# A change to a kernel

A Trainium2 kernel in raw Bass. Each change is traced through the code before it is run; then its result is given, and at the end why.

## The kernel

This version passes the check below. Parts that the changes do not touch are left out, as marked.

~~~python
import concourse.bass as bass
from concourse import mybir
from contextlib import ExitStack
P = 128
class Steps:
    def __init__(self, engine, sem):
        self.engine, self.sem, self.value, self.offset = engine, sem, 0, 0
    def mark(self, instruction):
        self.value += 1
        instruction.then_inc(self.sem, 1)
    def wait(self):
        self.engine.wait_ge(self.sem, self.value + self.offset)
    def wait_but_last(self):
        self.engine.wait_ge(self.sem, self.value + self.offset - 1)
    def done(self, instruction):
        self.mark(instruction)
        self.wait()
# ... lines 18 to 22 left out
def gnn_moe_kernel(nc, x, src, dst, edge_weight, W, bias, W_gat, att_src, att_dst, b_gat,
                   ln_gamma, ln_beta, W1, b1, W2, b2, edge_index, out):
    F32, I32, F16, BF16 = mybir.dt.float32, mybir.dt.int32, mybir.dt.float16, mybir.dt.bfloat16
    ALU, ACT, AX = mybir.AluOpType, mybir.ActivationFunctionType, mybir.AxisListType.X
    ds = bass.ds
    N, D = x.shape
    KD = D // P
    NT = -(-N // P)
    N_LAST = N - (NT - 1) * P
    NP_ = NT * P
    E1 = src.shape[0]
    G = 26
    NG = -(-E1 // (P * G))
# ... lines 36 to 42 left out
    PAIRS = G // 2
    U = 8
# ... lines 45 to 47 left out
    EX, _, HID = W1.shape
    KH = HID // P
    HEADS = att_src.shape[0]
    CH = HEADS * EX
    ROW = CH + 2 * HEADS
# ... lines 53 to 58 left out
    CG = -(-C2T // NG)
# ... lines 60 to 69 left out
    NS = CH + HEADS
    GAT_BLOCKS = (47, 47, 47, 47, 75)
    GAT_W = max(GAT_BLOCKS)
# ... lines 73 to 78 stand in the diff
    assert NT % T5 == 0 and P * C2E == E2 and HID % P == 0 and L <= P and C1 == C1_FULL + 1 and 0 < E1_TAIL < P
    LN_EPS = 1e-5
    BIG = 1e30
    MIDDLE = float(NP_ // 2)
    NO_CHUNK = 4096.0
    GROUPS4 = -(-NT // 4)
    BLK = 512
    TB = BLK // P
    NBLK = NT // TB
    assert NT == NBLK * TB + 1 and NP_ // 2 <= 2048
    ctx = ExitStack()
    with ctx:
        def sb(name, shape, dt=F32):
            return ctx.enter_context(nc.sbuf_tensor(name, shape, dt))
        def sem(name):
            return ctx.enter_context(nc.semaphore(name))
# ... lines 95 to 98 left out
        y_dram = nc.dram_tensor("expert_rows", [NP_, EX, D], F32, kind="Internal").ap()
        xs = sb("xs", [P, NT, D])
        big_t = sb("big_t", [P, KD * NP_])
        big_w = sb("big_w", [P, 2 * EX * KD * HID])
        big_h = sb("big_h", [P, 2 * KH * BLK])
        big_g = sb("big_g", [P, max(C2G * ROW, (C2T + 1) * NT)])
        big_y = sb("big_y", [P, 2 * TB * D])
        REGION = 4 * K1 + 9 * C1
        region = sb("region", [P, REGION])
        def part(place, start, shape, dt=F32):
            n = 1
            for s in shape:
                n *= s
            words = n if dt in (F32, I32) else -(-n // 2)
            assert start + words <= place.shape[1], (place.shape, start, shape)
            v = place[:, start:start + words]
            if dt is not F32:
                v = v.bitcast(dt)
            if len(shape) == 2:
                v = v.rearrange("p (a b) -> p a b", b=shape[1])
            elif len(shape) == 3:
                v = v.rearrange("p (a b c) -> p a b c", b=shape[1], c=shape[2])
            return v, start + words
        xT, _ = part(big_t, 0, [KD, NP_])
        ind1, n_ = part(big_t, 0, [NT, C1], F16)
        r5, n_ = part(big_t, n_, [T5, C1], F16)
        rows2, n_ = part(big_t, 0, [2, U2, 2 * P], F16)
        rows2 = rows2.rearrange("p s u (v e) -> p s u v e", v=2)
        olT0, n_ = part(big_t, n_, [U2, P])
        rsel, n_ = part(big_t, n_, [U2, NT])
        same, n_ = part(big_t, n_, [U2, P], F16)
        ocol, n_ = part(big_t, 0, [U2, C2], F16)
        olane2, n_ = part(big_t, n_, [U2, P], F16)
        oval2, n_ = part(big_t, n_, [U2, P], F16)
        W1_sb, n_ = part(big_w, 0, [KD, EX, HID])
        W2_sb, _ = part(big_w, n_, [EX, KH, D])
        cum1, _ = part(big_w, 0, [NT, C1], F16)
        OH, n_ = part(big_w, 0, [C2T, NT], BF16)
        CT, n_ = part(big_w, n_, [C2T, NT], BF16)
        TK = C2T // 3
        key_rows, _ = part(big_w, n_, [3, 2 * P], F16)
        key_rows = key_rows.rearrange("p b (v e) -> p b v e", v=2)[0:TK, :, :, :]
        h_ff, _ = part(big_h, 0, [2, KH, BLK])
        olane, _ = part(big_h, 0, [2, PAIRS * P * 2], BF16)
        olane = olane.rearrange("p s (h l e) -> p s h l e", h=PAIRS, e=2)
        GT, _ = part(big_g, 0, [C2G, ROW])
        ochunk, n_ = part(big_g, 0, [PAIRS, L * 2], BF16)
# ... lines 146 to 149 left out
        PT, _ = part(big_g, 0, [C2T + 1, NT])
        wt1, n_ = part(big_g, 3 * NT * NG, [C1])
        odd1, n_ = part(big_g, n_, [C1])
        loc1, n_ = part(big_g, n_, [C1], I32)
        low1, n_ = part(big_g, n_, [C1], I32)
        col1, n_ = part(big_g, n_, [C1], I32)
        mid1, n_ = part(big_g, n_, [C1], I32)
        y_sb, _ = part(big_y, 0, [2, TB * D])
        y_sb = y_sb.rearrange("p s (t d) -> p s t d", d=D)
        h_out, _ = part(big_y, 0, [T5, D])
        olT = (olT0, part(big_y, 0, [U2, P])[0])
        idx_s, n_ = part(region, 0, [K1], I32)
        w_s, n_ = part(region, n_, [K1])
        loc_s, n_ = part(region, n_, [K1])
        pack_i, n_ = part(region, n_, [K1], I32)
        n_sorting = n_
        lane1, n_ = part(region, n_, [C1], F16)
        chunk1, n_ = part(region, n_, [C1], F16)
        pay16, n_ = part(region, n_, [PARTS, C1], BF16)
        n_ranked = n_
        dst1, n_ = part(region, n_, [C1], I32)
        tile1, n_ = part(region, n_, [C1])
        n_tiled = n_
        src1, n_ = part(region, n_, [C1], I32)
        place1, n_ = part(region, n_, [C1])
        tmp1, n_ = part(region, n_, [C1], I32)
        lo2, n_ = part(region, n_ranked, [C2T])
        hi2, n_ = part(region, n_, [C2T])
        assert n_ <= n_tiled
        val2, n_ = part(region, n_, [C2T + LOOPS * U2])
        pos2, n_ = part(region, n_sorting, [C2T])
        lane2, n_ = part(region, n_, [C2T + LOOPS * U2])
        col2, n_ = part(region, n_, [C2T + LOOPS * U2])
        tmp2, n_ = part(region, n_, [C2T])
        tmp2i, n_ = part(region, n_, [C2T], I32)
        ad_e, n_ = part(region, 0, [HEADS, GAT_W + 1])
        m_e, n_ = part(region, n_, [HEADS, GAT_W + 1])
        e_e, n_ = part(region, n_, [HEADS, GAT_W])
        s_e, n_ = part(region, n_, [HEADS, GAT_W])
        ex_e, n_ = part(region, n_, [2 * HEADS, GAT_W])
        keep, n_ = part(region, n_, [C2])
        drop_f, n_ = part(region, n_, [C2])
        before, n_ = part(region, n_, [NT, P], BF16)
        x_in, n_ = part(region, n_, [3, P])
        x_max, n_ = part(region, n_, [P + 1])
        x_sum, n_ = part(region, n_, [P + 1])
        x_exp, n_ = part(region, n_, [2, P])
        x_val, n_ = part(region, n_, [P])
        x_in, x_exp = x_in[0:NS, :, :], x_exp[0:NS, :, :]
        x_max, x_sum, x_val = x_max[0:NS, :], x_sum[0:NS, :], x_val[0:NS, :]
        ident = sb("ident", [P, P])
# ... lines 201 to 205 left out
        first_g, _ = part(big_h, 0, [NT, NG])
        bias_b = sb("bias_b", [P, D])
        w_sb = sb("w_sb", [P, KD, D])
        wgat_sb = sb("wgat_sb", [P, KD, ROW])
# ... lines 210 to 216 stand in the diff
        xn = sb("xn", [P, T5, D])
        xnT = sb("xnT", [P, T5, KD, P])
        bucket = sb("bucket", [P, 6, NT])
        bucket_i = sb("bucket_i", [P, NT], I32)
# ... lines 221 to 228 left out
        stats, _ = part(rank2, 0, [NT, 6])
# ... lines 230 to 237 left out
        msgs, n_ = part(big_m, 0, [U, D])
        S1, _ = part(big_m, n_, [U, P])
        cnt = [part(big_m, i * NT * NG, [NT, NG])[0] for i in range(6)]
        cnt_i, _ = part(big_m, 6 * NT * NG, [NT, NG], I32)
        ol1, _ = part(big_m, 0, [2, CG, P], BF16)
# ... lines 243 to 251 left out
        first_i = sb("first_i", [P, 1], I32)
        first_row = sb("first_row", [P, ROW])
        carry_to = sb("carry_to", [P, NT])
        flag_any = sb("flag_any", [P, 4])
        key_tile, _ = part(starts, 0, [C2], I32)
        node_sums, n_ = part(big_m, 0, [NT, ROW])
        agg, n_ = part(big_m, n_, [NT, CH])
        agg2, n_ = part(big_m, n_, [NT, CH])
        node_carry, n_ = part(big_m, n_, [NT, COLS])
        node_exp, n_ = part(big_m, n_, [NT, 3 * HEADS])
        to_node, _ = part(big_w, 4 * EX * D, [NT, P])
        sc4 = sb("sc4", [P, EX, NT])
# ... lines 264 to 273 stand in the diff
        before_p, counts_p = (bank[b][:, 0:NT * NG] for b in (5, 6))
        turned = bank[5][0:L, 0:PARTS * P // 2].bitcast(BF16)
        moved = [bank[b][:, 0:K1] for b in (1, 2, 6, 7)]
        def turned_a(t):
            return bank[t % 2][:, 0:D]
        def projected_a(t):
            return bank[2 + t % 2][:, 0:D]
        def turned_b(t):
# ... lines 282 to 287 stand in the diff
            return bank[(0, 1, 4, 5)[u % AGG]][:, 0:D]
        names = """ld_src ld_dst ld_wt ld_x ld_w ld_keys ld_ffw pads_set consts dve_step pool_step
            counts_ready counts_mm ends_ready ends_mm geq_ready geq_mm rank_rows rank_mm
            sums_a squares_a scale_a var_a std_a xn_ready_a xn_T_a xnT_copied_a proj_mm_a proj_taken_a
# ... lines 292 to 296 left out
            keys_T keys_T_copied key_rows_sent olT_squares olT_ready ranked r_mm r_used
            lanes_ready lane_squares lane_hots perm_ready perm_scaled perm_used perm_mm perm_taken
            table_sent before_ready first_mm first_copied first_ready
# ... lines 300 to 313 stand in the diff
        @block.sync
        def _(sp):
            sp.wait_ge(S["pads_set"], 1)
            for place, array, landed in ((src1, src, "ld_src"), (dst1, dst, "ld_dst"), (wt1, edge_weight, "ld_wt")):
                sp.dma_start(place[:, 0:C1_FULL], array[0:P * C1_FULL].rearrange("(p c) -> p c", c=C1_FULL)).then_inc(S[landed], 16)
                with nc.allow_non_contiguous_dma(reason="the last few edges, one to a partition"):
                    sp.dma_start(place[0:E1_TAIL, C1_FULL:C1], array[P * C1_FULL:E1].rearrange("(p c) -> p c", c=1)).then_inc(S[landed], 16)
            sp.dma_start(key2[:, NT:C2], edge_index[1, :].rearrange("(p c) -> p c", c=C2E)).then_inc(S["ld_keys"], 16)
            sp.dma_start(src2[:, NT:C2], edge_index[0, :].rearrange("(p c) -> p c", c=C2E)).then_inc(S["ld_keys"], 16)
            sp.dma_start(w_sb[:, :, :], W.rearrange("(k p) n -> p k n", p=P)).then_inc(S["ld_w"], 16)
            sp.dma_start(wgat_sb[:, :, 0:CH], W_gat.rearrange("(k p) n -> p k n", p=P)).then_inc(S["ld_w"], 16)
            sp.dma_start(bias_b[:, :], bias.unsqueeze(0).to_broadcast([P, D])).then_inc(S["ld_w"], 16)
            for i, v in enumerate((att_src, att_dst)):
                sp.dma_start(att_b[:, i, :], v.rearrange("h e -> (h e)").unsqueeze(0).to_broadcast([P, CH])).then_inc(S["ld_w"], 16)
            for i, v in enumerate((ln_gamma, ln_beta, b_gat)):
                sp.dma_start(gam_b[:, i, :], v.unsqueeze(0).to_broadcast([P, CH])).then_inc(S["ld_w"], 16)
# ... lines 330 to 336 stand in the diff
            sp.wait_ge(S["keys_T_copied"], 6)
            sp.dma_start(rows_dram.rearrange("(b c) v e -> c b v e", b=3), key_rows[:, :, :, :]).then_inc(S["key_rows_sent"], 16)
            sp.wait_ge(S["key_rows_sent"], 16)
            sp.wait_ge(S["moved_mm"], 2 + NG)
            def load_rows(k, side):
                sp.dma_start(rows2[:, side, :, :, :], rows_dram[ds(k * U2, U2), :, :].unsqueeze(0).to_broadcast([P, U2, 2, P])
# ... lines 343 to 345 left out
            with sp.Fori(1, T2 // 2) as i:
                for side in range(2):
                    sp.wait_ge(S["ranked"], i * 2 + side - 1)
                    sp.wait_ge(S["olT_ready"], i * 2 + side - 1)
                    load_rows(i * 2 + side, side)
            sp.wait_ge(S["perm_taken"], 1)
            for e in range(EX):
                sp.dma_start(W1_sb[:, :, e, :], W1[e, :, :].rearrange("(k p) n -> p k n", p=P)).then_inc(S["ld_ffw"], 16)
                sp.dma_start(W2_sb[:, e, :, :], W2[e, :, :].rearrange("(k p) n -> p k n", p=P)).then_inc(S["ld_ffw"], 16)
            sp.wait_ge(S["proj_taken_b"], NT)
            sp.dma_start(gat_dram.rearrange("(t p) r -> p t r", p=P), GT[:, 0:NT, :]).then_inc(S["table_sent"], 16)
            def store_y(tile0, tiles, e, nth):
# ... lines 358 to 364 stand in the diff
                store_y(NBLK * TB, 1, e, NBLK * EX + e + 1)
# ... lines 366 to 386 stand in the diff
            pool.nop().then_inc(S["pads_set"], 1)
            steps.mark(pool.memset(ident[:, :], 0.0))
# ... lines 389 to 397 left out
            steps.wait()
            steps.mark(pool.memset(first_g[:, :, 0:1], 0.0))
            steps.mark(pool.affine_select(out=ident[:, :], in_=ident[:, :], compare_op=ALU.not_equal, fill=1.0, base=0,
# ... lines 401 to 405 left out
            steps.wait()
            steps.mark(pool.tensor_copy(ident16[:, :], ident[:, :]))
            steps.mark(pool.tensor_copy(ident_h[:, :], ident[:, :]))
            steps.done(pool.memset(tri16[:, :], 1.0))
# ... lines 410 to 416 stand in the diff
            pool.wait_ge(S["ranks_done"], 1)
            pool.wait_ge(S["ld_keys"], 32)
            steps.done(pool.memset(val2, 0.0))
            steps.mark(pool.tensor_scalar(val2[:, 0:C2], src2[:, :], MIDDLE, None, ALU.subtract))
            steps.mark(pool.memset(val2[:, C2T:C2T + NT], 1.0))
            steps.wait()
# ... lines 423 to 425 left out
            def gather_all(count, slots, rows, numbers, table, free, landed):
                for k in range(count):
                    pool.wait_ge(free, k + 1)
                    pool.indirect_dma_start(rows[:, k % slots, :], None, table,
                                            bass.IndirectOffsetOnAxis(ap=numbers[:, k:k + 1], axis=0)).then_inc(landed[k % slots], 16)
# ... lines 431 to 434 left out
            for k in range(C2):
# ... lines 436 to 439 left out
                pool.indirect_dma_start(GT[:, k, :], None, gat_dram,
                                        bass.IndirectOffsetOnAxis(ap=src_sorted[:, k:k + 1], axis=0)).then_inc(gat_in[sum(k >= end for end in ENDS)], 16)
            sums_rows = sums_dram.rearrange("(p c) r -> p c r", p=P)
            for k, end in enumerate(ENDS):
                begin = ENDS[k - 1] if k else 0
                pool.wait_ge(S["sums_ready"], k + 1)
                pool.dma_start(sums_rows[:, begin:end, :].rearrange("p c r -> p (c r)"),
                               GT[:, begin:end, :].rearrange("p c r -> p (c r)")).then_inc(S["sums_sent"], 16)
            pool.wait_ge(S["sums_sent"], 16 * len(ENDS))
# ... lines 449 to 451 left out
        def ln_a_act(act):
            act.wait_ge(S["ld_x"], 32)
            for t in range(NT):
                if t >= T5:
                    act.wait_ge(S["sums_a"], t - T5 + 1)
                nc.scalar.activation(xn[:, t % T5, :], xs[:, t, :], ACT.Copy, accum_out=mv[:, t, 0:1]).then_inc(S["sums_a"], 1)
            act.wait_ge(S["sums_a"], NT)
            nc.scalar.activation(bucket[:, 5, :], mv[:, :, 0], ACT.Copy, scale=-1.0 / D).then_inc(S["sums_a"], 1)
# ... lines 460 to 467 left out
            def apply(t):
                if t >= T5:
                    act.wait_ge(S["xn_T_a"], t - T5 + 1)
                nc.scalar.activation(xn[:, t % T5, :], xs[:, t, :], ACT.Identity, scale=rstd[:, 3, t:t + 1],
                                     bias=mv[:, t, 0:1]).then_inc(S["xn_ready_a"], 1)
            def copy(t):
                act.wait_ge(S["xn_T_a"], t + 1)
# ... lines 475 to 478 left out
            def take(t):
# ... lines 480 to 482 left out
                nc.scalar.activation(h_out[:, t % T5, :], projected_a(t), ACT.Copy).then_inc(S["proj_taken_a"], 1)
# ... lines 484 to 491 left out
        def ln_b_act(act):
# ... lines 493 to 497 left out
            def take(t):
                act.wait_ge(S["proj_mm_b"], t + 1)
                nc.scalar.activation(GT[:, t, :], projected_b(t), ACT.Copy).then_inc(S["proj_taken_b"], 1)
# ... lines 501 to 513 left out
        def _(act):
            act.wait_ge(S["pads_set"], 1)
            act.dma_start(xs[:, 0:NT - 1, :], x[0:(NT - 1) * P, :].rearrange("(t p) d -> p t d", p=P)).then_inc(S["ld_x"], 16)
            act.dma_start(xs[0:N_LAST, NT - 1, :], x[(NT - 1) * P:N, :]).then_inc(S["ld_x"], 16)
# ... lines 518 to 520 left out
            act.nop().then_inc(S["up_free"], KH)
            act.nop().then_inc(S["down_taken"], TB)
            ln_a_act(act)
            for n in range(6):
                act.wait_ge(S["keys_T"], n + 1)
                nc.scalar.activation(key_rows[:, n // 2, n % 2, :], bank[n % 4][0:TK, 0:P], ACT.Copy).then_inc(S["keys_T_copied"], 1)
            act.wait_ge(S["keys_ready"], 1)
            act.wait_ge(S["ranks_done"], 1)
            def group_leaves(g, side):
                act.wait_ge(S["hots_used"], g + 3)
                act.wait_ge(S["group_T_mm"], g + 1)
                nc.scalar.activation(group_sb[:, :, :], bank[3 + side][:, 0:PARTS * L].rearrange("p (v l) -> p v l", v=PARTS),
                                     ACT.Copy).then_inc(S["group_copied"], 1)
            def counts_leave(g):
                act.wait_ge(S["cnt_mm"], g + 2)
                nc.scalar.activation(CT[:, ds(g * CG, CG), :], bank[0][:, 0:CG * NT].rearrange("p (u t) -> p u t", u=CG),
                                     ACT.Copy).then_inc(S["cnt_copied"], 1)
            def group_T_leaves(g):
                act.wait_ge(S["group_T_mm"], g + 2)
                act.wait_ge(S["moved_mm"], g + 2)
                nc.scalar.activation(group_T[:, :, :], turned.rearrange("p (v l) -> p v l", v=PARTS),
                                     ACT.Copy).then_inc(S["group_T_copied"], 1)
# ... lines 543 to 546 left out
            def sort_turn(g, side, first=False):
# ... lines 548 to 553 left out
                nc.scalar.activation(ol1[:, side, :, :], ol1[:, side, :, :], ACT.Relu, scale=-2.0, bias=ones[:, 0:1]).then_inc(S["ol_ready"], 1)
# ... lines 555 to 568 left out
            def row_hots(i, side):
# ... lines 570 to 572 left out
                nc.scalar.activation(olT[side], rows2[:, side, :, 0, :], ACT.Square, scale=-1.0, bias=iota_p[:, 0:1]).then_inc(S["olT_squares"], 1)
                act.wait_ge(S["olT_squares"], k + 1)
                nc.scalar.activation(olT[side], olT[side], ACT.Relu, scale=-2.0, bias=ones[:, 0:1]).then_inc(S["olT_ready"], 1)
            for u in range(T5):
                act.wait_ge(h_sent[u], 16 * (NT // T5))
            def dest_hots(k):
# ... lines 579 to 585 left out
                nc.scalar.activation(S1[:, DU:U, :], S1[:, DU:U, :], ACT.Relu, scale=-2.0, bias=ones[:, 0:1]).then_inc(S["act_relu"], 1)
# ... lines 587 to 601 left out
            with act.Fori(0, T2 + LOOPS) as i:
# ... lines 603 to 607 left out
                nc.scalar.activation(olane2, olane2, ACT.Relu, scale=-2.0, bias=ones[:, 0:1]).then_inc(S["lane_hots"], 1)
# ... lines 609 to 615 left out
            def hidden(tokens, e, up_before, down_before):
                act.wait_ge(S["down_mm"], 2 * TB + down_before)
# ... lines 618 to 621 left out
            def rows(tiles, e, down_before, stored_before):
                if stored_before is not None:
                    act.wait_ge(y_stored[e % 2], stored_before)
                for t in range(tiles):
                    act.wait_ge(S["down_mm"], 2 * TB + down_before + (t + 1))
                    nc.scalar.activation(y_sb[:, e % 2, t, :], bank[4 + t][:, 0:D], ACT.Copy).then_inc(S["down_taken"], 1)
                act.wait_ge(S["down_taken"], TB + down_before + tiles)
# ... lines 629 to 632 left out
            def block_act(i, first):
                for e in range(EX + 1):
                    if e < EX:
                        hidden(BLK, e, (i * EX + e) * KH, (i * EX + (e - 1)) * TB)
# ... lines 637 to 643 stand in the diff
                exponentials(i, ex_e[:, :, 0:GAT_BLOCKS[0]])
            block_act(NBLK - 1, False)
            all_before = NBLK * EX * TB
            for e in range(EX + 1):
                if e < EX:
                    hidden(P, e, (NBLK * EX + e) * KH, all_before - TB if e == 0 else all_before + e - 1)
                if e:
                    rows(1, e - 1, all_before + e - 1, (NBLK * (EX // 2) + (e - 1) // 2) * 16)
            for k in range(NBLK - 2, len(ENDS)):
                exponentials(k + 1, ex_e[:, :, 0:ENDS[k] - ENDS[k - 1]])
            exponentials(len(ENDS) + 1, x_exp)
            for n, tiles in enumerate((range(0, 20), range(20, NT))):
                act.wait_ge(S["carry_mm"], n + 1)
                nc.scalar.activation(node_carry[:, tiles[0]:tiles[-1] + 1, :],
                                     bank[n][:, 0:len(tiles) * COLS].rearrange("p (t c) -> p t c", c=COLS), ACT.Copy).then_inc(S["carry_copied"], 1)
            exponentials(len(ENDS) + 2, node_exp[:, :, 0:2 * HEADS])
            act.wait_ge(S["var_c"], 1)
# ... lines 661 to 672 stand in the diff
                if t >= 2:
                    pe.wait_ge(S["xnT_copied_a"], t - 1)
                for k in range(KD):
                    last = nc.tensor.transpose(turned_a(t)[:, k * P:(k + 1) * P], xn[:, t % T5, k * P:(k + 1) * P], ident[:, :])
                last.then_inc(S["xn_T_a"], 1)
            def project(t):
# ... lines 679 to 681 left out
                for k in range(KD):
                    last = nc.tensor.matmul(projected_a(t), xnT[:, t % T5, k, :], w_sb[:, k, :], start=(k == 0), stop=(k == KD - 1))
# ... lines 684 to 691 left out
            def transpose(t):
                pe.wait_ge(S["xn_ready_b"], t + 1)
                if t >= 4:
                    pe.wait_ge(S["xT_done"], t - 3)
                for k in range(KD):
                    last = nc.tensor.transpose(turned_b(t)[:, k * P:(k + 1) * P], xn[:, t % T5, k * P:(k + 1) * P], ident[:, :])
                last.then_inc(S["xn_T_b"], 1)
# ... lines 699 to 712 left out
        def _(pe):
# ... lines 714 to 720 left out
            pe.nop().then_inc(S["down_mm"], 2 * TB)
# ... lines 722 to 725 left out
            pe.wait_ge(S["counts_ready"], 1)
            flat = cnt[0][:, :, :].rearrange("p b g -> p (b g)")
            nc.tensor.matmul(before_p, tri[:, :], flat, start=True, stop=True)
# ... lines 729 to 735 stand in the diff
            pe.wait_ge(S["keys_ready"], 1)
            for n in range(6):
                if n >= 4:
                    pe.wait_ge(S["keys_T_copied"], n - 3)
                nc.tensor.transpose(bank[n % 4][0:TK, 0:P],
                                    (lo2, keyc2)[n % 2][:, n // 2 * TK:(n // 2 + 1) * TK], ident[:, :]).then_inc(S["keys_T"], 1)
# ... lines 742 to 844 left out
            def up(tokens, e, off, up_before):
                for j in range(KH):
# ... lines 847 to 851 left out
            def down(tiles, e, up_before, taken):
                pe.wait_ge(S["up_free"], up_before + 2 * KH)
# ... lines 854 to 861 stand in the diff
                last = nc.tensor.matmul(bank[4][:, 0:1], before[:, t, :], ones16[:, :], start=(t == 0), stop=(t == NT - 1))
            last.then_inc(S["first_mm"], 1)
            pe.wait_ge(S["first_copied"], 1)
            nc.tensor.matmul(bank[5][0:P - 1, 0:1], ident[:, 1:P], first_f[:, 0:1], start=True, stop=True).then_inc(S["first_mm"], 1)
# ... lines 866 to 871 stand in the diff
                        up(BLK, e, i * BLK, (i * EX + e) * KH)
                    if e:
                        down(TB, e - 1, (i * EX + (e - 1)) * KH, (i * EX + (e - 1)) * TB + 1)
            with pe.Fori(0, NBLK) as i:
                block_pe(i)
            for e in range(EX + 1):
                if e < EX:
                    up(P, e, NBLK * BLK, (NBLK * EX + e) * KH)
                if e:
                    m = NBLK * EX
                    down(1, e - 1, (m + e - 1) * KH, m * TB + 1 if e == 1 else TB + m * TB + e - 1)
            pe.wait_ge(S["down_taken"], TB + NBLK * EX * TB + EX)
            pe.wait_ge(S["cols_ready"], 1)
            for n in range(3):
                last = nc.tensor.transpose(bank[6][0:NS, n * P:(n + 1) * P], edge_cols[:, n, :], ident[:, :])
            last.then_inc(S["cols_T"], 1)
            pe.wait_ge(S["across_ready"], 1)
            nc.tensor.transpose(bank[7][:, 0:NS], x_max[:, 0:P], ident[0:NS, 0:NS])
            nc.tensor.transpose(bank[7][:, NS:2 * NS], x_sum[:, 0:P], ident[0:NS, 0:NS]).then_inc(S["across_T"], 1)
            pe.wait_ge(S["carried"], 1)
            pe.wait_ge(S["to_node_ready"], NT)
            for n, tiles in enumerate((range(0, 20), range(20, NT))):
                for t in tiles:
# ... lines 895 to 916 stand in the diff
            V = nc.vector
            dve.nop().then_inc(S["agg_free"], AGG)
# ... lines 919 to 924 left out
            steps.done(V.tensor_single_scalar(tmp1, src1, 7, ALU.logical_shift_right))
# ... lines 926 to 945 left out
            for first in range(0, NT, T5):
                for b in range(first, first + T5):
                    indicate(b)
                steps.wait()
# ... lines 950 to 954 left out
            steps.wait()
# ... lines 956 to 969 left out
            steps.wait()
# ... lines 971 to 980 left out
            steps.wait()
# ... lines 982 to 1004 left out
            steps.wait()
# ... lines 1006 to 1051 left out
            steps.wait()
# ... lines 1053 to 1057 left out
            def hots_turn(g, side):
# ... lines 1059 to 1076 left out
                V.tensor_tensor(OH[:, g * CG:(g + 1) * CG, :], iota16[:, 0:NT].unsqueeze(1).to_broadcast([P, CG, NT]),
                                hi2[:, g * CG:(g + 1) * CG].unsqueeze(2).to_broadcast([P, CG, NT]), ALU.is_equal).then_inc(S["tile_hots_ready"], 1)
# ... lines 1079 to 1089 left out
            steps.wait()
# ... lines 1091 to 1100 left out
            def sum_chunk(turn, tiles, u, made=U):
                dve.wait_ge(S["slots_free"], U + turn * U + (u + 1))
                dve.wait_ge(S["agg_free"], AGG + turn * U + u)
                acc = xs[:, ds(tiles[u], 1), :].rearrange("p a d -> p (a d)")
                V.tensor_tensor(acc, acc, agg_bank(u), ALU.add).then_inc(S["agg_free"], 1)
                if u < made:
# ... lines 1107 to 1113 stand in the diff
            dve.wait_ge(S["bias_added"], NT)
            for u in range(U):
                sum_chunk(0, tiles, u)
# ... lines 1117 to 1119 left out
            steps.done(V.tensor_tensor(base2, bucket[:, 3, :], bucket[:, 2, :], ALU.subtract))
            steps.done(V.tensor_tensor(base2, base2, bank[2][:, 0:NT], ALU.add))
            steps.done(V.tensor_tensor(bucket[:, 4, :], base2, tot2, ALU.add))
            steps.done(V.tensor_scalar(endpos[:, :], bucket[:, 4, :], 1.0, None, ALU.subtract))
            wide = gate[:, :, :].rearrange("p e t -> p (e t)")[:, 0:KD * CH].rearrange("p (k c) -> p k c", k=KD)
            for a in range(2):
# ... lines 1126 to 1131 stand in the diff
                for u in range(U):
                    sum_chunk(turn, tiles, u, DU if turn + 1 == RANK_0 else U)
                    for t in range((turn - 1) * U + u, NT, (COUNT_TURNS - 1) * U):
                        steps.mark(V.tensor_tensor_scan(PT[:, 1:C2T + 1, t], ones[:, 0:1].to_broadcast([P, C2T]), CT[:, :, t],
                                                        bucket[:, 1, t:t + 1], ALU.mult, ALU.add))
            steps.wait()
# ... lines 1138 to 1177 left out
            steps.wait()
# ... lines 1179 to 1198 left out
            for n, tiles in enumerate(LN_PARTS):
# ... lines 1200 to 1202 left out
                steps.wait()
                for t in tiles:
                    steps.mark(V.bn_aggr(mv[:, t, :], stats[:, t, :]))
                steps.wait()
# ... lines 1207 to 1234 left out
            def gat_block(k):
                c0, c1 = ENDS[k - 1] if k else 0, ENDS[k]
                w = c1 - c0
                dve.wait_ge(gat_in[k], 16 * w)
# ... lines 1239 to 1247 left out
                steps.wait()
# ... lines 1249 to 1252 left out
                steps.wait()
# ... lines 1254 to 1261 left out
                rows = GT[:, c0:c1, 0:CH].rearrange("p c (h e) -> p c h e", e=EX)
# ... lines 1263 to 1265 left out
                steps.wait()
# ... lines 1267 to 1270 left out
                steps.wait()
# ... lines 1272 to 1283 left out
            dve.wait_ge(S["cols_T"], 1)
# ... lines 1285 to 1290 left out
            dve.wait_ge(S["down_mm"], 2 * TB + EX * (NBLK * TB + 1))
            for t in range(NT):
                V.tensor_scalar(to_node[:, t, :], iota_k[:, 0:P], carry_to[:, t:t + 1], None, ALU.is_equal).then_inc(S["to_node_ready"], 1)
            dve.wait_ge(S["exp_out"], len(ENDS) + 1)
# ... lines 1295 to 1300 left out
            dve.nop().then_inc(S["carried"], 1)
# ... lines 1302 to 1311 left out
            dve.wait_ge(S["exp_out"], len(ENDS) + 2)
            for v, first, scale in ((node_sums, 0, node_exp[:, :, 0:HEADS]), (node_carry, HEADS, node_exp[:, :, HEADS:2 * HEADS])):
                rows = v[:, :, first:first + CH].rearrange("p t (h e) -> p t h e", e=EX)
                steps.mark(V.tensor_tensor(rows, rows, scale.unsqueeze(3).to_broadcast([P, NT, HEADS, EX]), ALU.mult))
                steps.mark(V.tensor_tensor(v[:, :, first + CH:first + NS], v[:, :, first + CH:first + NS], scale, ALU.mult))
            steps.wait()
# ... lines 1318 to 1344 left out
            for a in range(EX):
                for b in range(a + 1, EX):
                    steps.done(V.tensor_tensor(pair[:, 0, :], sc4[:, a, :], sc4[:, b, :], ALU.is_ge))
                    steps.mark(V.tensor_tensor(rank4[:, b, :], rank4[:, b, :], pair[:, 0, :], ALU.add))
                    steps.mark(V.scalar_tensor_tensor(rank4[:, a, :], rank4[:, a, :], 1.0, pair[:, 0, :], ALU.add, ALU.subtract))
                    steps.wait()
# ... lines 1351 to 1353 left out
            steps.done(V.tensor_tensor(gate[:, :, :], sc4[:, :, :], pair[:, 1, :].unsqueeze(1).to_broadcast([P, EX, NT]), ALU.subtract))
            dve.nop().then_inc(S["wexp_in"], 1)
            dve.wait_ge(S["wexp_out"], 1)
            steps.done(V.tensor_tensor(gate[:, :, :], gate[:, :, :], rank4[:, :, :], ALU.mult))
            steps.done(V.tensor_reduce(pair[:, 2, :], gate[:, :, :].rearrange("p e t -> p t e"), AX, ALU.add))
# ... lines 1359 to 1385 stand in the diff
def kernel(**inputs):
    import numpy as _np
    import concourse.bacc as _bacc
# ... lines 1389 to 1400 left out
~~~

## The check

Each version is built for the chip and then run in the instruction-level simulator with its race detector on. The run must end, and the outputs must be finite and agree with the reference within bounds. A version can fail by a data race, a semaphore race, a deadlock, NaN or inf, wrong values, a read of memory that it has not written, or a refusal by the build. The simulator fills memory that was never written with NaN and refuses most reads of bytes that still belong to an earlier tile.

## Change 1, to the kernel above

~~~diff
--- before.py
+++ after.py
@@ -73,6 +73,10 @@
     ENDS = [sum(GAT_BLOCKS[:k + 1]) for k in range(len(GAT_BLOCKS))] + [C2]
     COLS = 1 + HEADS + CH + HEADS
     FIRST_AT = 40
+    Y_EARLY, Y_GT, DIAGS = 1, 7, 4
+    PE_TILES = [t for t in range(1, NT, 2)]
+    DVE_TILES = [t for t in range(NT) if t not in PE_TILES]
+    B2_ROWS = 68
     T5 = 5
     assert NG % 2 == 0 and T2 % 2 == 0 and C2T % 3 == 0 and CG * NG == C2T and K1 // U == MARK_0 + LOOPS
     assert U2 % SUB == 0 and CG * NT <= 512 and G % 2 == 0 and PARTS * L <= 512
@@ -210,7 +214,9 @@
         att_b = sb("att_b", [P, 2, CH])
         gam_b = sb("gam_b", [P, 3, CH])
         b1_sb = sb("b1_sb", [P, EX, KH])
-        b2_sb = sb("b2_sb", [EX, D])
+        b2_sb = sb("b2_sb", [B2_ROWS, D])
+        b2_parts = sb("b2_parts", [B2_ROWS, D], BF16)
+        expert_ones = sb("expert_ones", [B2_ROWS, EX, P], BF16)
         mv = sb("mv", [P, NT, 2])
         rstd = sb("rstd", [P, 4, NT])
         eps_c = sb("eps_c", [P, 1])
@@ -264,10 +270,12 @@
         gate = sb("gate", [P, EX, NT])
         rank4 = sb("rank4", [P, EX, NT])
         pair = bucket
-        gT, n_ = part(big_g, 0, [NT, P])
-        gT = gT[0:EX, :, :]
-        y_in = [part(place, i * EX * D, [EX, D])[0] for place, slots in ((big_h, 4), (big_w, 4), (big_t, 6)) for i in range(slots)]
-        YS = len(y_in)
+        xnT_words = xnT.rearrange("p u k n -> p (u k n)")
+        y_in = [part(place, i * EX * D, [EX, D])[0]
+                for place, slots in ((xnT_words, Y_EARLY), (big_h, 4), (big_w, 4), (big_t, 6), (big_g, Y_GT), (region, 5))
+                for i in range(slots)][0:NT]
+        diag, _ = part(big_y, 0, [DIAGS, EX * P])
+        diag = diag.rearrange("p u (e n) -> p u e n", e=EX)
         bank = [ctx.enter_context(nc.psum_tensor(f"bank{i}", [P, 512], F32)) for i in range(8)]
         AGG = 4
         ranks_p = bank[4][:, 0:C1]
@@ -282,6 +290,8 @@
             return bank[t % 4][:, 0:D]
         def projected_b(t):
             return bank[4 + t % 4][:, 0:ROW]
+        def combined(n):
+            return bank[(0, 1, 4, 5)[n % 4]][:, 0:D]
         LN_PARTS = (range(0, 8), range(8, NT))
         TAKE_LAG = 6
         def agg_bank(u):
@@ -300,14 +310,14 @@
             up_mm up_free down_mm down_taken y_ready
             cols_ready cols_T across_ready across_T carried exp_in exp_out to_node_ready carry_mm carry_copied
             sums_ready sums_sent var_c std_c wexp_in wexp_out
-            gate_ready gate_T gate_T_copied gb_mm gb_used out_ready out_sent""".split()
+            gate_ready diag_ready combined_mm out_by_act out_by_dve out_sent b2_ready""".split()
         S = {n: sem(n) for n in names}
         h_sent = [sem(f"h_sent{u}") for u in range(T5)]
         gathered = [sem(f"gathered{u}") for u in range(U)]
         gat_in = [sem(f"gat_in{k}") for k in range(len(ENDS))]
         y_stored = [sem(f"y_stored{s}") for s in range(2)]
         rows_landed = [sem(f"rows_landed{s}") for s in range(2)]
-        y_loaded = [sem(f"y_loaded{s}") for s in range(YS)]
+        y_loaded = [sem(f"y_loaded{s}") for s in range(-(-NT // 2))]
         sums_in = sem("sums_in")
         first_in = sem("first_in")
         block = ctx.enter_context(nc.Block())
@@ -330,7 +340,8 @@
             with nc.allow_non_contiguous_dma(reason="2048 bias words, once"):
                 for e in range(EX):
                     sp.dma_start(b1_sb[:, e, :], b1[e, :].rearrange("(j p) -> p j", p=P)).then_inc(S["ld_w"], 16)
-            sp.dma_start(b2_sb[:, :], b2).then_inc(S["ld_w"], 16)
+            for part_of_b2 in range(3):
+                sp.dma_start(b2_sb[32 * part_of_b2:32 * part_of_b2 + EX, :], b2).then_inc(S["ld_w"], 16)
             for t in range(NT):
                 sp.wait_ge(S["proj_taken_a"], t + 1)
                 sp.dma_start(h_dram[t * P:(t + 1) * P, :], h_out[:, t % T5, :]).then_inc(h_sent[t % T5], 16)
@@ -358,7 +369,15 @@
                 sp.wait_ge(S["y_ready"], nth)
                 sp.dma_start(y_dram[ds(tile0 * P, tiles * P), e, :].rearrange("(t p) d -> p t d", p=P),
                              y_sb[:, e % 2, 0:tiles, :]).then_inc(y_stored[e % 2], 16)
-            with sp.Fori(0, NBLK) as i:
+            def load_y(t):
+                sp.dma_start(y_in[t], y_dram[t * P:(t + 1) * P, :, :]).then_inc(y_loaded[t // 2], 16)
+            for e in range(EX):
+                store_y(0, TB, e, e + 1)
+            for s in range(2):
+                sp.wait_ge(y_stored[s], 16 * (EX // 2))
+            for t in range(Y_EARLY):
+                load_y(t)
+            with sp.Fori(1, NBLK) as i:
                 for e in range(EX):
                     store_y(i * TB, TB, e, i * EX + (e + 1))
             for e in range(EX):
@@ -366,21 +385,30 @@
             for s in range(2):
                 sp.wait_ge(y_stored[s], 16 * (EX // 2) * (NBLK + 1))
             sp.wait_ge(S["down_mm"], 2 * TB + EX * (NBLK * TB + 1))
-            def load_y(t):
-                sp.dma_start(y_in[t % YS], y_dram[t * P:(t + 1) * P, :, :]).then_inc(y_loaded[t % YS], 16)
-            for t in range(YS):
+            sp.wait_ge(gat_in[len(ENDS) - 1], 16 * (ENDS[-1] - ENDS[-2]))
+            for t in range(Y_EARLY, Y_EARLY + 14):
+                load_y(t)
+            sp.wait_ge(S["sums_sent"], 16 * len(ENDS))
+            sp.wait_ge(S["cols_T"], 1)
+            for t in range(Y_EARLY + 14, Y_EARLY + 14 + Y_GT):
+                load_y(t)
+            sp.wait_ge(S["carried"], 1)
+            for t in range(Y_EARLY + 14 + Y_GT, NT):
                 load_y(t)
             for t in range(NT):
-                sp.wait_ge(S["out_ready"], t + 1)
+                if t in PE_TILES:
+                    sp.wait_ge(S["out_by_act"], PE_TILES.index(t) + 1)
+                else:
+                    sp.wait_ge(S["out_by_dve"], DVE_TILES.index(t) + 1)
                 rows = P if t < NT - 1 else N_LAST
                 sp.dma_start(out[t * P:t * P + rows, :], xs[0:rows, t, :]).then_inc(S["out_sent"], 16)
-                if t + YS < NT:
-                    load_y(t + YS)
             sp.wait_ge(S["out_sent"], 16 * NT)
         @block.gpsimd
         def _(pool):
             steps = Steps(pool, S["pool_step"])
             steps.mark(pool.memset(xs[:, NT - 1, :], 0.0))
+            steps.mark(pool.memset(b2_sb[:, :], 0.0))
+            steps.mark(pool.memset(b2_parts[:, :], 0.0))
             for v in (src1, dst1, wt1):
                 steps.mark(pool.memset(v[:, C1_FULL:C1], 0))
             steps.wait()
@@ -410,7 +438,7 @@
             steps.done(pool.affine_select(out=tri16[:, :], in_=tri16[:, :], compare_op=ALU.is_gt, fill=0.0, base=0,
                                           pattern=[[-1, P]], channel_multiplier=1))
             pool.nop().then_inc(S["consts"], 1)
-            pool.wait_ge(S["ld_w"], 16 * (8 + EX + 1))
+            pool.wait_ge(S["ld_w"], 16 * (8 + EX + 3))
             for t in range(NT):
                 pool.wait_ge(S["xn_ready_a"], t + 1)
                 pool.tensor_tensor(xs[:, t, :], xs[:, t, :], bias_b[:, :], ALU.add).then_inc(S["bias_added"], 1)
@@ -637,7 +665,7 @@
                     if e:
                         stored = None if first and e - 1 < 2 else (i * (EX // 2) + (e - 1) // 2) * 16
                         rows(TB, e - 1, (i * EX + (e - 1)) * TB, stored)
-            act.wait_ge(S["ld_w"], 16 * (8 + EX + 1))
+            act.wait_ge(S["ld_w"], 16 * (8 + EX + 3))
             block_act(0, True)
             with act.Fori(1, NBLK - 1) as i:
                 block_act(i, False)
@@ -661,12 +689,23 @@
             nc.scalar.activation(pair[:, 1, :], pair[:, 0, :], ACT.Sqrt).then_inc(S["std_c"], 1)
             act.wait_ge(S["wexp_in"], 1)
             nc.scalar.activation(gate[:, :, :], gate[:, :, :], ACT.Exp).then_inc(S["wexp_out"], 1)
+            for s in range(2):
+                act.wait_ge(y_stored[s], 16 * (EX // 2) * (NBLK + 1))
             act.wait_ge(S["gate_ready"], 1)
-            for j in range(GROUPS4):
-                tiles = min(4, NT - j * 4)
-                act.wait_ge(S["gate_T"], j + 1)
-                nc.scalar.activation(gT[:, 4 * j:4 * j + tiles, :],
-                                     bank[2 + j % 2][0:EX, 0:tiles * P].rearrange("p (t n) -> p t n", n=P), ACT.Copy).then_inc(S["gate_T_copied"], 1)
+            def gate_diagonals(n):
+                if n >= DIAGS:
+                    act.wait_ge(S["combined_mm"], n - DIAGS + 1)
+                for e in range(EX):
+                    last = nc.scalar.activation(diag[:, n % DIAGS, e, :], ident[:, :], ACT.Copy, scale=gate[:, e, PE_TILES[n]:PE_TILES[n] + 1])
+                last.then_inc(S["diag_ready"], 1)
+            def combined_leaves(n):
+                act.wait_ge(S["combined_mm"], n + 1)
+                nc.scalar.activation(xs[:, PE_TILES[n], :], combined(n), ACT.Copy).then_inc(S["out_by_act"], 1)
+            for n in range(len(PE_TILES) + 1):
+                if n < len(PE_TILES):
+                    gate_diagonals(n)
+                if n:
+                    combined_leaves(n - 1)
         def ln_a_pe(pe):
             def transpose(t):
                 pe.wait_ge(S["xn_ready_a"], t + 1)
@@ -729,7 +768,7 @@
             nc.tensor.matmul(counts_p, ones[:, :], flat, start=True, stop=True).then_inc(S["counts_mm"], 1)
             pe.wait_ge(S["ends_ready"], 1)
             nc.tensor.matmul(bank[7][0:NT, K1:K1 + 1], bucket[0:1, 3, :], ones[0:1, 0:1], start=True, stop=True).then_inc(S["ends_mm"], 1)
-            pe.wait_ge(S["ld_w"], 16 * (8 + EX + 1))
+            pe.wait_ge(S["ld_w"], 16 * (8 + EX + 3))
             ln_a_pe(pe)
             pe.wait_ge(S["geq_ready"], 1)
             nc.tensor.matmul(bank[7][0:1, 0:K1], ones[0:NT, 0:1], geq, start=True, stop=True).then_inc(S["geq_mm"], 1)
@@ -854,8 +893,9 @@
                 for t in range(tiles):
                     pe.wait_ge(S["down_taken"], taken + t)
                     for j in range(KH):
-                        last = nc.tensor.matmul(bank[4 + t][:, 0:D], h_ff[:, e % 2, j, t * P:(t + 1) * P], W2_sb[:, e, j, :],
-                                                start=(j == 0), stop=(j == KH - 1))
+                        nc.tensor.matmul(bank[4 + t][:, 0:D], h_ff[:, e % 2, j, t * P:(t + 1) * P], W2_sb[:, e, j, :],
+                                         start=(j == 0), stop=False)
+                    last = nc.tensor.matmul(bank[4 + t][:, 0:D], expert_ones[:, e, :], b2_parts[:, :], start=False, stop=True)
                     last.then_inc(S["down_mm"], 1)
             pe.wait_ge(S["before_ready"], NT)
             for t in range(NT):
@@ -866,6 +906,7 @@
             pe.wait_ge(S["first_copied"], 2)
             pe.wait_ge(S["xT_done"], NT)
             pe.wait_ge(S["ld_ffw"], 16 * 2 * EX)
+            pe.wait_ge(S["b2_ready"], 1)
             def block_pe(i):
                 for e in range(EX + 1):
                     if e < EX:
@@ -895,22 +936,14 @@
                     last = nc.tensor.matmul(bank[n][:, (t - tiles[0]) * COLS:(t - tiles[0] + 1) * COLS], to_node[:, t, :], carry[:, :],
                                             start=True, stop=True)
                 last.then_inc(S["carry_mm"], 1)
-            pe.wait_ge(S["gate_ready"], 1)
-            for j in range(GROUPS4 + 1):
-                if j < GROUPS4:
-                    if j >= 2:
-                        pe.wait_ge(S["gate_T_copied"], j - 1)
-                    for t in range(4 * j, min(4 * j + 4, NT)):
-                        last = nc.tensor.transpose(bank[2 + j % 2][0:EX, (t % 4) * P:(t % 4 + 1) * P], gate[:, :, t], ident[:, :])
-                    last.then_inc(S["gate_T"], 1)
-                if j == 0:
-                    continue
-                pe.wait_ge(S["gate_T_copied"], j)
-                for t in range(4 * j - 4, min(4 * j, NT)):
-                    if t >= 4:
-                        pe.wait_ge(S["gb_used"], t - 3)
-                    rows = bank[(0, 1, 4, 5)[t % 4]][:, 0:D]
-                    nc.tensor.matmul(rows, gT[:, t, :], b2_sb[:, :], start=True, stop=True).then_inc(S["gb_mm"], 1)
+            for n, t in enumerate(PE_TILES):
+                pe.wait_ge(y_loaded[t // 2], 16 * min(2, NT - t // 2 * 2))
+                pe.wait_ge(S["diag_ready"], n + 1)
+                if n >= 4:
+                    pe.wait_ge(S["out_by_act"], n - 3)
+                for e in range(EX):
+                    nc.tensor.matmul(combined(n), diag[:, n % DIAGS, e, :], y_in[t][:, e, :], start=(e == 0), stop=False)
+                nc.tensor.matmul(combined(n), ident[:, :], xs[:, t, :], start=False, stop=True).then_inc(S["combined_mm"], 1)
         @block.vector
         def _(dve):
             steps = Steps(dve, S["dve_step"])
@@ -1107,7 +1140,7 @@
                     dest_hots(turn + 1, u)
             for u in range(U):
                 dest_hots(0, u)
-            dve.wait_ge(S["ld_w"], 16 * (8 + EX + 1))
+            dve.wait_ge(S["ld_w"], 16 * (8 + EX + 3))
             tot2, base2 = bucket[:, 0, :], bucket[:, 1, :]
             dve.wait_ge(S["cnt_copied"], NG + 1)
             tiles = tiles_of(0)
@@ -1126,6 +1159,20 @@
                 steps.done(V.tensor_tensor(wide, wgat_sb[:, :, 0:CH], att_b[:, a, :].unsqueeze(1).to_broadcast([P, KD, CH]), ALU.mult))
                 steps.done(V.tensor_reduce(wgat_sb[:, :, CH + a * HEADS:CH + (a + 1) * HEADS],
                                            wide.rearrange("p k (h e) -> p k h e", e=EX), AX, ALU.add))
+            dve.wait_ge(S["xn_T_a"], NT)
+            high, rest = (xn[0:B2_ROWS, i, :] for i in range(2))
+            high_bits, rest_bits = high.bitcast(I32), rest.bitcast(I32)
+            steps.done(V.tensor_scalar(high_bits, b2_sb.bitcast(I32)[:, :], 16, 16, ALU.logical_shift_right, ALU.logical_shift_left))
+            steps.mark(V.tensor_copy(b2_parts[0:EX, :], high[0:EX, :]))
+            steps.done(V.tensor_tensor(rest, b2_sb[:, :], high, ALU.subtract))
+            steps.done(V.tensor_scalar(high_bits, rest_bits, 16, 16, ALU.logical_shift_right, ALU.logical_shift_left))
+            steps.mark(V.tensor_copy(b2_parts[32:32 + EX, :], high[32:32 + EX, :]))
+            steps.done(V.tensor_tensor(rest, rest, high, ALU.subtract))
+            steps.mark(V.tensor_copy(b2_parts[64:64 + EX, :], rest[64:64 + EX, :]))
+            steps.done(V.tensor_tensor(carry_to[0:B2_ROWS, 0:EX], ident[0:B2_ROWS, 0:EX], ident[0:B2_ROWS, 32:32 + EX], ALU.add))
+            steps.done(V.tensor_tensor(carry_to[0:B2_ROWS, 0:EX], carry_to[0:B2_ROWS, 0:EX], ident[0:B2_ROWS, 64:64 + EX], ALU.add))
+            steps.done(V.tensor_copy(expert_ones[:, :, :], carry_to[0:B2_ROWS, 0:EX].unsqueeze(2).to_broadcast([B2_ROWS, EX, P])))
+            dve.nop().then_inc(S["b2_ready"], 1)
             steps.mark(V.tensor_copy(PT[:, 0, :], base2))
             for turn in range(1, COUNT_TURNS):
                 tiles = tiles_of(turn)
@@ -1359,27 +1406,23 @@
             steps.done(V.reciprocal(pair[:, 3, :], pair[:, 2, :]))
             steps.done(V.tensor_tensor(gate[:, :, :], gate[:, :, :], pair[:, 3, :].unsqueeze(1).to_broadcast([P, EX, NT]), ALU.mult))
             dve.nop().then_inc(S["gate_ready"], 1)
-            def add_pair(tiles):
-                for t in tiles:
-                    dve.wait_ge(S["gb_mm"], t + 1)
-                    V.tensor_tensor(xs[:, t, :], xs[:, t, :], bank[(0, 1, 4, 5)[t % 4]][:, 0:D], ALU.add).then_inc(S["gb_used"], 1)
-                    dve.wait_ge(S["gb_used"], t + 1)
-                    dve.nop().then_inc(S["out_ready"], 1)
-            pairs = [range(t, min(t + 2, NT)) for t in range(0, NT, 2)]
-            for n, tiles in enumerate(pairs):
+            pairs = [DVE_TILES[n:n + 2] for n in range(0, len(DVE_TILES), 2)]
+            for tiles in pairs:
                 for e in range(EX):
                     for t in tiles:
-                        dve.wait_ge(y_loaded[t % YS], 16 * (t // YS + 1))
-                        steps.mark(V.scalar_tensor_tensor(xs[:, t, :], y_in[t % YS][:, e, :], gate[:, e, t:t + 1], xs[:, t, :],
-                                                          ALU.mult, ALU.add))
-                        if len(tiles) == 2:
-                            steps.wait_but_last()
+                        dve.wait_ge(y_loaded[t // 2], 16 * min(2, NT - t // 2 * 2))
+                        if e == EX - 1:
+                            if t == tiles[-1]:
+                                steps.wait()
+                            V.scalar_tensor_tensor(xs[:, t, :], y_in[t][:, e, :], gate[:, e, t:t + 1], xs[:, t, :],
+                                                   ALU.mult, ALU.add).then_inc(S["out_by_dve"], 1)
                         else:
-                            steps.wait()
-                steps.wait()
-                if n:
-                    add_pair(pairs[n - 1])
-            add_pair(pairs[-1])
+                            steps.mark(V.scalar_tensor_tensor(xs[:, t, :], y_in[t][:, e, :], gate[:, e, t:t + 1], xs[:, t, :],
+                                                              ALU.mult, ALU.add))
+                            if len(tiles) == 2:
+                                steps.wait_but_last()
+                            else:
+                                steps.wait()
 _NAMES = ["x", "src", "dst", "edge_weight", "L0_gnn_W", "L0_gnn_bias", "L0_ffn_W_gat", "L0_ffn_att_src", "L0_ffn_att_dst",
           "L0_ffn_b_gat", "L0_ffn_ln_gamma", "L0_ffn_ln_beta", "L0_ffn_W1", "L0_ffn_b1", "L0_ffn_W2", "L0_ffn_b2",
           "L0_ffn_edge_index"]
~~~

### Trace

1. The hunks in order.
 - Constants: `Y_EARLY, Y_GT, DIAGS = 1, 7, 4`, odd `PE_TILES`, even `DVE_TILES`, `B2_ROWS = 68`.
 - Buffers: `b2_sb` grows to 68 partitions; `b2_parts` and `expert_ones` (BF16) are added.
 - `y_in` is one slot per tile over `xnT`, `big_h`, `big_w`, `big_t`, `big_g`, `region`; `diag` lies in `big_y`; `gT` goes.
 - `combined(n)` uses banks 0, 1, 4, 5; the semaphores are renamed, with `y_loaded` one per pair.
 - SP: three b2 loads, first block's stores peeled, loads staged by waits, no reload ring.
 - Pool: two memsets. All shown `ld_w` totals become `8 + EX + 3`.
 - ACT: diagonals and PSUM evacuation. PE: a bias matmul in `down`, a `b2_ready` wait, combining matmuls. DVE: the split of b2 and a new last loop.

2. Sizes. `B2_ROWS = 68` with row groups at 0, 32, 64 matches EX = 4. `assert NT == NBLK * TB + 1`, TB = 4, `NT % T5 == 0`, and `range(20, NT)` in one bank are consistent with NT = 25. The slots are 1+4+4+6+7+5 = 27, cut to 25. `xnT` has 5·D words and takes one slot of 4·D. `big_t` has 25·D words against 24·D. `big_y` has 8·D words; `diag` needs 2048, so D ≥ 256, and D = 256 gives exactly 2048. Sizes of `big_g` and `region` depend on left-out lines; `part` asserts them at build. Growth is about 1.5 KiB a partition, and the total cannot be formed.

3. Can the b2 loads race with the zeroing? Pool marks both memsets, runs `steps.wait()`, then increments `pads_set`; SP starts with `sp.wait_ge(S["pads_set"], 1)`. The load count is 2+1+2+3 = 8, plus EX, plus 3, equal to every changed total. Closed.

4. The split of b2. DVE has waited for `ld_w` and then for `xn_T_a` ≥ NT, so PE has finished reading `xn`. `high_bits` is b2 shifted right and left by 16, a truncated bf16 value. The Trainium skill says shifts in raw-bit mode are exact. Rows 0–3 take the high part, `rest = b2 - high`, rows 32–35 its high part, rows 64–67 the remainder. Each overwrite of `high` follows a `steps.done`, whose wait covers the marked copy too. Rows outside the groups stay zero from the memset. `expert_ones[r, e, :]` is 1 for r = e, 32+e, 64+e through the three ident slices. Operands start at partition 0, or both at 32 or 64, so no quadrant mismatch appears. `carry_to` is scratch there, and its shown reader comes later. A later `ln_b` write of `xn` depends on DVE's later statistics.

5. Does the bias matmul disturb the group? j = 0 has `start=True`, the rest have `start=False`, and the new one has `start=False, stop=True` on the same bank and columns. PSUM sets `has_written` at j = 0, so the bias accumulates. Operands are [68,128] and [68,D], both BF16. `pe.wait_ge(S["b2_ready"], 1)` precedes all blocks. The `down_mm` count per tile is unchanged. Every y row now holds its b2, which replaces the removed gate-times-b2 product.

6. Early load. After block 0 each `y_stored[s]` is awaited at 32, the full total of its two stores, so y_dram rows 0–511 are in place. Tile 0 goes to `xnT`; SP itself waited on every `proj_taken_a`, behind the last projection reading `xnT`. If `ln_b` stages through it, PE's wait for `xT_done` at NT lies ahead of block 0. The loop then runs from 1 to NBLK − 1, and the tail total is 16·2·(NBLK+1), correct.

7. Later loads. Tiles 1–14 go to `big_h`, `big_w`, `big_t` after all `down_mm`: h_ff, W1, W2 and xT have been read. `to_node` starts at `4 * EX * D`, after the four slots. Tiles 15–21 overwrite GT: `sums_sent` at its full total covers the DMA reads, and `cols_T` follows DVE's `cols_ready`. Tiles 22–24 take `region` words 0–3071 at D = 256, over edge arrays and `before`, after `carried`. Could a DVE line after `carried` still read `keep` or `drop_f`? Lines 1302–1311 are left out; the first printed consumers afterwards are node arrays in `big_m`. No printed line conflicts.

8. `y_loaded[t // 2]`: tiles 0 and 1 share slot 0, and the waiters ask `16 * min(2, 25 - 0)` = 32, everything posted there. Tile 24 asks 16 on slot 12. No partial count is used, so the warning on shared DMA semaphores does not bite.

9. ACT and PE ring. ACT waits for all `y_stored` before writing `diag` over `y_sb`, and for `gate_ready`. For n = 0, 1 it writes diagonals, then empties n = 0. At n = 4 it waits `combined_mm` ≥ 1, so slot 0 has been read; PE at n = 4 waits `out_by_act` ≥ 1, so bank 0 is empty. At n = 11 the waits are 8 and 8. Is `diag_ready` on the last of four writes sufficient? ScalarE's queue is strict FIFO and the updates are engine-attached; the last one finishing follows the first three. ACT needs `combined_mm` n − 3, which PE can supply from diagonals already written, so no cycle exists. Banks 0 and 1 were emptied through `carry_copied` before the gates; 4 and 5 through `down_taken`.

10. Values. lhsT is diagonal with gate[p], so the result is gate·y per token; `ident` times `xs` adds the residual in the same group. `gate` as a `[P,1]` scale is a legal ScalarE operand. The last tile, 24, belongs to DVE.

11. DVE loop, tiles 0 and 2. After e = 2, tile 2, `wait_but_last` ensures tile 0 is done, so tile 0 at e = 3 needs no wait. For tile 2 at e = 3 `steps.wait()` covers its own e = 2. The single tile 24 waits every time. `out_by_dve` rises in program order, matching `DVE_TILES.index(t) + 1`. ACT's `xs` tiles are disjoint from these.

12. SP waits for `gat_in`, `sums_sent`, `cols_T` and `carried`, none depending on its later loads, so no deadlock appears. The riskiest new access is the load over `region`, closed by `carried` as far as printed. The forecast is a pass, with residual doubt about left-out sizes and readers.

Verdict before the run: it passes the check (chance of passing: 75 in 100).

### Result

The version passed the check. It also gave the right result on a Trainium2 chip.

## Why change 1 passed

A near version failed with a data race:

~~~text
RaceCondition: Single-core race (core 0)
WRITE(big_y) without proper synchronization with prior op READ(big_y) that updates y_stored0 to 224, but this WRITE only waited on y_stored0 >= 208. The prior op is SDMA packets on HWDGE queue of SP (qSPDynamicHW) engines 0,1,2,3,4,5,6,7,8,9,10,11,12,13,14,15 (#109 on engine 0).
Prior Instruction I-233 :  SP DMACopy wait:S[y_ready]>=27 out=[dt.float32@expert_rows_set+3146240:[[1024, 128], [1, 256]]] in=[dt.float32@big_y_set:[[2048, 128], [1, 256]]] queue=qSPDynamicHW mode=Copy oob_is_err=True cce_op=AluOpType.bypass single_packet=False ant_dge_precooked=True  update:S[y_stored0]+=16
[cut]
~~~

From that version to this one:

~~~diff
--- before.py
+++ after.py
@@ -690,4 +690,6 @@
             act.wait_ge(S["wexp_in"], 1)
             nc.scalar.activation(gate[:, :, :], gate[:, :, :], ACT.Exp).then_inc(S["wexp_out"], 1)
+            for s in range(2):
+                act.wait_ge(y_stored[s], 16 * (EX // 2) * (NBLK + 1))
             act.wait_ge(S["gate_ready"], 1)
             def gate_diagonals(n):
~~~

`diag` lies over `big_y`, the same 2048 words as `y_sb`: 4 slots of EX·P = 512 words on 2·TB·D = 8·256. The ScalarE write of `diag[:, 0, ...]` therefore lands on rows that SP's last stores may still be reading.

Without the added loop, ACT's latest wait on `y_stored[0]` is the one in `rows(1, e - 1, ...)` for expert 2: (6·2 + 1)·16 = 208. That covers 13 stores; the 14th carries expert 2's own tail rows. In the near version the message names that store: I-233, waiting `y_ready` >= 27 = 6·4 + 2 + 1, reading `big_y` and bringing `y_stored0` to 224. The part of it that is printed does not name the writing instruction; the first ScalarE diagonal into slot 0 is likely.

`gate_ready` does not help: the printed DVE lines before it carry no wait on `y_stored`, and nothing that ACT waits for before its first diagonals comes from SP after SP's own wait at that total. The added `act.wait_ge(y_stored[s], 16 * (EX // 2) * (NBLK + 1))` asks 16·2·7 = 224 on both slots, everything ever posted there. The Trainium skill says only the full DMA increment means the data has moved, and that engines synchronise only through semaphores; these rules decide the case.

The trace in hindsight. The forecast was right. Step 9 decided it: "ACT waits for all `y_stored` before writing `diag` over `y_sb`", with the total checked in step 6 (16·2·7 = 224). Step 12 called the load over `region` the riskiest access; the near run shows an actual failure at `diag`, which step 9 had already closed. The sizes of `big_g` and `region` in step 2, the staging of `ln_b` in steps 4 and 6, and the readers of `region` after `carried` in step 7 rested on left-out lines. The build settles the sizes, and the simulator's race detector reported nothing on the others; the chip run gave the right result.

To carry over. When a new buffer is laid over a DMA staging buffer, check that the engine writing it waits for the final store's full completion count. A wait made before refilling a staging slot covers only the earlier stores, not the one that carries the refill.
